# A change to a kernel

A Trainium2 kernel in raw Bass. Each change is traced through the code before it is run; then its result is given, and at the end why.

## The inputs

From the reference program:

~~~python
kernel_name = 'mk_flamingo_gated_d2_seqx_r4_70efb1'
~~~

The reference program's inputs, by name, type and shape:

~~~text
x: float32 [16, 256, 512]
ctx_2048: float32 [16, 256, 512]
g_xattn: float32 [2]
g_ffn: float32 [2]
L0_ffn_gate_w: float32 [2048, 512]
L0_ffn_up_w: float32 [2048, 512]
L0_ffn_down_w: float32 [512, 2048]
L1_xattn_decay: float32 []
L1_xattn_W_in: float32 [512, 512]
L1_xattn_b_in: float32 [512]
L1_xattn_W_out: float32 [512, 512]
L1_xattn_b_out: float32 [512]
L1_xattn_gamma: float32 [512]
L1_xattn_beta: float32 [512]
L1_ffn_gate_up_packed: int32 [2816, 64]
L1_ffn_gate_up_scales: float16 [4, 2816]
L1_ffn_down_packed: int32 [512, 176]
L1_ffn_down_scales: float16 [11, 512]
~~~

## The kernel

This version passes the check below. Parts that the changes do not touch are left out, as marked.

~~~python
from contextlib import ExitStack
import concourse.bass as bass
from concourse import mybir
from concourse.alu_op_type import AluOpType as ALU
F32 = mybir.dt.float32
F32R = mybir.dt.float32r
F16 = mybir.dt.float16
BF16 = mybir.dt.bfloat16
F8E5 = mybir.dt.float8e5
I32 = mybir.dt.int32
ACT = mybir.ActivationFunctionType
AX = mybir.AxisListType
P = 128
# ... lines 14 to 16 left out
WT_COLS = 3 * 512
CHUNK_TILES = 12
# ... lines 19 to 28 left out
        for lag, body in stages:
# ... lines 30 to 41 left out
def wait_item(eng, sem, n, back=0, per=1, of=None):
# ... lines 43 to 47 left out
def wait_slot(eng, sem, n, slot, slots, dmas=1):
# ... lines 49 to 51 left out
class Memory:
# ... lines 53 to 58 left out
    def sem(self, name):
        return self.ctx.enter_context(self.nc.semaphore(name))
    def sems(self, name, n):
        return [self.sem(f"{name}{i}") for i in range(n)]
def split_matmul(pe, out, stationary, moving, first, last):
    for n, (a, b) in enumerate(HIHI_HILO_LOHI):
        mm = pe.matmul(out, stationary[a], moving[b], start=first and n == 0, stop=last and n == 2)
    return mm
def ticks(n_ticks, stages):
    for t in range(n_ticks):
        for lag, count, body in stages:
            if 0 <= t - lag < count:
                body(t - lag)
def weight_place(W, i):
    c, kind, j = i // CHUNK_TILES, i % CHUNK_TILES // 4, i % 4
    at = kind * 512 + j * P
    return [w[:, c % 2, :, at:at + P] for w in W]
def attend(nc, io, shared, W):
    B, S, D = io["x"].shape
    ST, DB = S // P, D // P
    NX, NL, RING = 5, 4, 6
    NW = 2 * CHUNK_TILES
    NS = 512 // BLOCK
    with ExitStack() as ctx:
        m = Memory(nc, ctx)
        X = m.sbuf("x_tiles", [P, NX, ST, D])
        C = m.sbuf("ctx_tiles", [P, 2, ST, D])
        CT = m.sbuf("ctx_transposed", [P, DB, S])
        Q = m.sbuf("q", [P, ST, D])
        Qp = [m.sbuf(f"q_{s}", [P, ST, D], F32R) for s in ("hi", "lo")]
        Kp = [m.sbuf(f"k_{s}", [P, 2, ST, D], F32R) for s in ("hi", "lo")]
        Vp = [m.sbuf(f"vT_{s}", [P, 2, DB, S], F32R) for s in ("hi", "lo")]
        Ep = [m.sbuf(f"exp_{s}", [P, RING, D], F32R) for s in ("hi", "lo")]
        L = m.sbuf("w_tiles", [P, NL, 512])
# ... lines 93 to 109 left out
        cw_rows, summ = Q[0:2 * B, 0], Q[0:B, 1]
# ... lines 111 to 117 left out
        x_loaded, x_stored = m.sems("x_loaded", 3), m.sems("x_stored", 2)
        c_loaded, ct_loaded = m.sems("c_loaded", 2), m.sem("ct_loaded")
        w_loaded = m.sems("w_loaded", NL)
# ... lines 121 to 126 left out
        q_ready, qhi_ready, qlo_ready = m.sem("q_ready"), m.sem("qhi_ready"), m.sem("qlo_ready")
        khi_ready, klo_ready = m.sem("khi_ready"), m.sem("klo_ready")
        vhi_ready, vlo_ready = m.sem("vhi_ready"), m.sem("vlo_ready")
# ... lines 130 to 134 left out
        w_turned, w_hi, w_lo = m.sem("w_turned"), m.sem("w_hi"), m.sem("w_lo")
# ... lines 136 to 142 left out
        x_out = shared["x1"].rearrange("(b t p) d -> b p t d", p=P, t=ST)
        w_in = io["w_tiles"].rearrange("(i p) d -> i p d", p=P)
        gates, ident = shared["gates"], shared["ident"]
# ... lines 146 to 157 left out
        def _(sp):
            def load_x(n):
                if n >= NX:
                    sp.wait_ge(x_stored[(n - NX) % 2], loaded_at(n - NX, 2))
# ... lines 162 to 172 stand in the diff
                    sp.wait_ge(w_turned, i - NL + 1)
                sp.dma_start(L[:, i % NL], w_in[i]).then_inc(w_loaded[i % NL], 16)
            def const(dst, src, loaded=consts_loaded):
                sp.dma_start(dst, src).then_inc(loaded, 16)
# ... lines 177 to 183 left out
            load_w(0)
            load_w(1)
            load_ct(0)
            load_c(1)
            const(gates[:, 0:2], io["g_xattn"].rearrange("(a n) -> a n", a=1).to_broadcast([P, 2]))
            const(gates[:, 2:4], io["g_ffn"].rearrange("(a n) -> a n", a=1).to_broadcast([P, 2]))
            load_w(2)
            load_x(2)
            load_w(3)
            next_w = NL
            for t in range(T_ALL):
                while next_w < min(NW, w_first(t + 2)):
                    load_w(next_w)
                    next_w += 1
                if 3 <= t + 2 < B:
                    load_x(t + 2)
                if 1 <= t - 1 < B:
                    load_ct(t - 1)
# ... lines 202 to 208 stand in the diff
                if t == B // 2:
                    const(WinT[:], io["W_inT"].rearrange("(e p) n -> p e n", p=P), projections_loaded)
                    const(bin_[:], io["b_in"], projections_loaded)
# ... lines 212 to 214 left out
            sp.dma_start(shared["summary"], summ).then_inc(summary_stored, 16)
# ... lines 216 to 219 left out
        def _(pool):
            pool.memset(ident[:], 0.0).then_inc(const_order, 1)
            pool.memset(shared["minus_half"][:], -0.5).then_inc(const_order, 1)
# ... lines 223 to 227 left out
            def rstd_of(n):
# ... lines 229 to 234 left out
                own_wait(pool, shared["passed_pool"])
                pool.tensor_scalar(veps[:], mv[:, h, :, 1], LN_EPS, float(D), ALU.add, ALU.mult).then_inc(rstd_order, 1)
                pool.tensor_scalar(minus_mean[:], mv[:, h, :, 0], -1.0, None, ALU.mult).then_inc(rstd_order, 1)
                pool.wait_ge(rstd_order, n * 3 + 2)
                pool.tensor_tensor(rstd[:, h], veps[:], shared["minus_half"][:, 0:ST], ALU.pow).then_inc(rstd_order, 1)
                pool.wait_ge(rstd_order, n * 3 + 3)
                pool.tensor_tensor(shift[:, h], minus_mean[:], rstd[:, h], ALU.mult).then_inc(shift_ready, 1)
# ... lines 242 to 255 stand in the diff
                pool.tensor_tensor(w, w, A[:, i % 2], ALU.subtract).then_inc(w_sub, 1)
                pool.wait_ge(w_sub, i + 1)
                wb = w.rearrange("p (k i) -> p k i", i=BLOCK)
                pool.tensor_tensor(wb, wb, w_scale[:, i % NL].unsqueeze(2).to_broadcast([P, NS, BLOCK]),
                                   ALU.mult).then_inc(w_back, 1)
            rstd_of(0)
            for t in range(T_ALL):
# ... lines 263 to 268 left out
                if at_tick(t - 1, 1) is not None:
# ... lines 270 to 272 left out
                if at_tick(t, 0) is not None:
                    w_values(at_tick(t, 0))
        @block.scalar
        def _(act):
            act.wait_ge(consts_loaded, 16 * CONSTS)
            act.activation(gates[:], gates[:], ACT.Tanh).then_inc(gates_ready, 1)
            act.activation(keep[0:1, 1:2], keep[0:1, 0:1], ACT.Sigmoid).then_inc(keep_ready, 1)
            def k_hi(n):
# ... lines 281 to 283 left out
                    act.wait_ge(cw_added, n - 1)
                act.activation(Kp[0][:, h], C[:, h], ACT.Copy).then_inc(khi_ready, 1)
            def norm(n, t):
# ... lines 287 to 293 stand in the diff
                act.wait_ge(q_ready, (n + 1) * ST)
                if n:
                    act.wait_ge(scores_ready, n * DB)
                act.activation(Qp[0][:], Q[:], ACT.Copy).then_inc(qhi_ready, 1)
# ... lines 298 to 302 left out
            def e_hi(n, e):
                h, at = n % 2, n * DB + e
                act.wait_ge(rz_ready, n * 2 + e // 2 + 1)
                if at >= RING:
                    before, k = divmod(at - RING, DB)
# ... lines 308 to 311 left out
                act.activation(Ep[0][:, at % RING], pS[e][:], ACT.Copy, scale=rz[:, h, e:e + 1]).then_inc(ehi_ready, 1)
            def v_hi(n):
# ... lines 314 to 317 left out
                act.activation(Vp[0][:, h], CT[:], ACT.Copy).then_inc(vhi_ready, 1)
            def w_absolute(i):
# ... lines 320 to 322 left out
                act.activation(A[:, i % 2], L[:, i % NL], ACT.Abs, scale=ROUNDER_GAIN).then_inc(w_abs, 1)
            def w_high(i):
                act.wait_ge(w_turned, i + 1)
                act.activation(weight_place(W, i)[0], pT[:].rearrange("p (k i) -> p k i", i=P), ACT.Copy).then_inc(w_hi, 1)
            for t in range(T_ALL):
# ... lines 328 to 345 left out
                if at_tick(t, 0) is not None:
# ... lines 347 to 356 left out
        def _(dve):
# ... lines 358 to 363 left out
            def norm_aggregate(n):
                if n >= 2:
                    dve.wait_ge(shift_ready, n - 1)
                for k in range(ST):
                    dve.wait_ge(stats_ready, n * ST + k + 1)
                    own_wait(dve, shared["passed_dve"])
# ... lines 370 to 373 left out
            def inverse_sums(n, pair):
                h = n % 2
                dve.wait_ge(exps_ready, n * DB + pair * 2 + 2)
                own_wait(dve, shared["passed_dve"])
                dve.reciprocal(rz[:, h, pair * 2:pair * 2 + 2], zsum[:, h, pair * 2:pair * 2 + 2]).then_inc(rz_ready, 1)
            def e_lo(n, e):
                h, at = n % 2, n * DB + e
                dve.wait_ge(ehi_ready, at + 1)
                dve.scalar_tensor_tensor(out=Ep[1][:, at % RING], in0=pS[e][:], scalar=rz[:, h, e:e + 1],
                                         in1=Ep[0][:, at % RING].bitcast(F32), op0=ALU.mult,
                                         op1=ALU.subtract).then_inc(elo_ready, 1)
# ... lines 385 to 389 left out
            def w_values(i):
# ... lines 391 to 395 left out
                dve.tensor_scalar(scale, scale, 1.0 / FP8_MAX, SCALE_MIN, ALU.mult, ALU.max).then_inc(w_order, 1)
# ... lines 397 to 399 left out
                dve.tensor_tensor(w, w, rinv.unsqueeze(2).to_broadcast([P, NS, BLOCK]), ALU.mult).then_inc(w_order, 1)
            def w_round(i):
# ... lines 402 to 404 left out
                dve.tensor_tensor(L[:, i % NL], L[:, i % NL], A[:, i % 2], ALU.add).then_inc(w_front, 1)
            def w_low(i):
                hi, lo = weight_place(W, i)
                dve.wait_ge(w_hi, i + 1)
                dve.tensor_tensor(lo, pT[:].rearrange("p (k i) -> p k i", i=P), hi.bitcast(F32), ALU.subtract).then_inc(w_lo, 1)
# ... lines 410 to 414 left out
            dve.tensor_tensor_scan(row[:, ::-1], keep[0:1, 1:2].to_broadcast([1, S]), ones[0:1, 0:1].to_broadcast([1, S]),
                                   0.0, ALU.mult, ALU.add).then_inc(row_ready, 1)
            dve.wait_ge(weights_psum, 1)
            dve.tensor_scalar(wcol[:], pT[:, 0:ST], 1.0 / S, None, ALU.mult).then_inc(weights_ready, 1)
# ... lines 419 to 423 left out
            for k in range(ST):
                dve.tensor_tensor(wsel[:, k, 2 * B + 1:2 * B + 2], wcol[:, k:k + 1],
                                  wsel[:, k, 2 * B:2 * B + 1].bitcast(F32), ALU.subtract).then_inc(wsel_ready, 1)
# ... lines 427 to 429 left out
            for t in range(T_ALL):
# ... lines 431 to 437 left out
                if at_tick(t - 2, 1) is not None:
# ... lines 439 to 447 left out
                if at_tick(t, 0) is not None:
# ... lines 449 to 452 left out
                if at_tick(t, 0) is not None:
                    w_round(at_tick(t, 0))
                if at_tick(t - 1, 0) is not None:
                    w_low(at_tick(t - 1, 0))
                if at_tick(t, 1) is not None:
# ... lines 458 to 460 left out
                if at_tick(t, 1) is not None:
                    w_round(at_tick(t, 1))
                if t == B:
# ... lines 464 to 467 left out
                    dve.tensor_scalar(bw[:], bin_[:], sumw[:, 0:1], None, ALU.mult).then_inc(states_ready, 1)
# ... lines 469 to 472 left out
                    dve.tensor_tensor(cw[:], cw[:], halves[:, :, :, 1], ALU.add).then_inc(cw_ready, 1)
                    dve.wait_ge(states_psum, 1)
                    dve.wait_ge(states_ready, 1)
                    for e in range(DB):
                        dve.tensor_scalar(states[:, e], pC[:, e * B:(e + 1) * B], bw[:, e:e + 1], None, ALU.add).then_inc(states_ready, 1)
# ... lines 478 to 480 left out
        def _(pe):
            pe.wait_ge(row_ready, 1)
            for k in range(ST):
                mm = pe.matmul(pT[:, k:k + 1], row[0:1, k * P:(k + 1) * P], ones[0:1, 0:1], start=True, stop=True)
            mm.then_inc(weights_psum, 1)
            pe.wait_ge(weights_ready, 1)
            for k in range(ST):
                mm = pe.matmul(pT[:, 8:9], ones[:], wcol[:, k:k + 1], start=k == 0, stop=k == ST - 1)
# ... lines 489 to 496 stand in the diff
                    for k in range(ST):
                        mm = split_matmul(pe, pS[e][:], [x[:, h, k, e * P:(e + 1) * P] for x in Kp],
                                          [x[:, k] for x in Qp], k == 0, k == ST - 1)
                    mm.then_inc(scores_ready, 1)
            def weigh_ctx(n):
                h, at = n % 2, 2 * B - 2 * n
                if n == 0:
                    pe.wait_ge(wsel_ready, 1 + 2 * ST)
                for k in range(ST):
                    for part in (0, 1):
                        mm = pe.matmul(pC[0:2 * B, :], wsel[:, k, at:at + 2 * B], Kp[part][:, h, k],
                                       start=n == 0 and k == 0 and part == 0, stop=n == B - 1 and k == ST - 1 and part == 1)
# ... lines 509 to 515 stand in the diff
                    for k in range(ST):
                        if e == 0 and n:
                            pe.wait_ge(out_added, (n - 1) * ST + k + 1)
                        mm = split_matmul(pe, pO[k][:], [v[:, h, e, k * P:(k + 1) * P] for v in Vp],
                                          [x[:, at % RING] for x in Ep], e == 0, e == DB - 1)
                        if e == DB - 1:
                            mm.then_inc(out_ready, 1)
                    if e < DB - 1:
                        mm.then_inc(e_used, 1)
            def turn_w(i):
# ... lines 526 to 529 left out
                else:
                    pe.wait_ge(w_lo, i)
                for k in range(DB):
                    mm = pe.transpose(pT[:, k * P:(k + 1) * P], L[:, i % NL, k * P:(k + 1) * P], ident[:])
                mm.then_inc(w_turned, 1)
            for t in range(T_ALL):
# ... lines 536 to 539 left out
                if at_tick(t - 1, 0) is not None:
# ... lines 541 to 543 left out
                if at_tick(t - 1, 1) is not None:
                    turn_w(at_tick(t - 1, 1))
                if t == B:
                    pe.wait_ge(rows_ready, 1)
                    pe.wait_ge(w_lo, NW)
                    for e in range(DB):
                        mm = pe.transpose(pT[:, e * 2 * B:(e + 1) * 2 * B], cw_rows[:, e * P:(e + 1) * P], ident[0:2 * B, 0:2 * B])
                    mm.then_inc(cw_turned, 1)
                    pe.wait_ge(projections_loaded, 16 * 4)
                    pe.wait_ge(cw_ready, 2)
                    for e in range(DB):
                        for h in range(DB):
                            mm = pe.matmul(pC[:, e * B:(e + 1) * B], WinT[:, h, e * P:(e + 1) * P], cw[:, h], start=h == 0, stop=h == DB - 1)
                    mm.then_inc(states_psum, 1)
                    pe.wait_ge(states_ready, 1 + DB)
                    for e in range(DB):
                        pe.matmul(pT[0:B, :], states[:, e], WoutT[:, e], start=e == 0, stop=False)
                    pe.matmul(pT[0:B, :], ones[0:1, 0:B], bout[:], start=False, stop=True).then_inc(summary_psum, 1)
def mx_ffn(nc, io, shared, Ws):
# ... lines 563 to 571 stand in the diff
    with ExitStack() as ctx:
        m = Memory(nc, ctx)
        XR = m.sbuf("x_residual", [P, D])
        XE = m.sbuf("x_quantised", [P, 2, D])
        V = m.sbuf("h_quantised", [P, 2, 512])
        A, A_x, A_w = (m.sbuf(f"{n}_rounders", [P, 512], BF16) for n in ("h", "x", "w2"))
        XT = [m.sbuf(f"xT_{s}", [P, 2, DB, P], F32R) for s in ("hi", "lo")]
        HT = [m.sbuf(f"hT_{s}", [P, KB, P], F32R) for s in ("hi", "lo")]
        L = m.sbuf("w_tiles2", [P, NL, 512])
        stats, mv = m.sbuf("ln_stats2", [P, 6]), m.sbuf("mean_var2", [P, 2])
        veps, minus_mean = m.sbuf("var_eps2", [P, 1]), m.sbuf("minus_mean2", [P, 1])
        rstd, shift = m.sbuf("rstd2", [P, 1]), m.sbuf("minus_mean_rstd2", [P, 1])
        h_scale, x_scale, w_scale = m.sbuf("h_scales", [P, 2, NS]), m.sbuf("x_scales", [P, 2, NS]), m.sbuf("w_scales2", [P, NL, NS])
        rinv = m.sbuf("scale_inverses", [P, 3, NS])
        pG = [m.psum(f"pGate{i}") for i in range(2)]
# ... lines 587 to 593 stand in the diff
        rstd_order, shift_ready = m.sem("rstd_order2"), m.sem("shift_ready2")
        normed = m.sem("normed")
        x_order, x_abs, x_max, x_front, x_sub, x_deq = (m.sem(f"x2_{n}") for n in ("order", "abs", "max", "front", "sub", "deq"))
        x_turned, x_hi, x_lo = m.sem("x_turned"), m.sem("x_hi"), m.sem("x_lo")
        gu_ready, silu_ready, h_ready = m.sem("gate_up_ready"), m.sem("silu_ready"), m.sem("h_ready")
        h_order, h_abs, h_max, h_front, h_sub, h_deq = (m.sem(f"h2_{n}") for n in ("order", "abs", "max", "front", "sub", "deq"))
        h_turned, h_hi, h_lo = m.sem("h_turned"), m.sem("h_hi"), m.sem("h_lo")
        w_order, w_abs, w_max, w_front, w_sub, w_deq = (m.sem(f"w2_{n}") for n in ("order", "abs", "max", "front", "sub", "deq"))
        w_turned, w_hi, w_lo = m.sem("w2_turned"), m.sem("w2_hi"), m.sem("w2_lo")
        down_done, y_added = m.sem("down_done"), m.sem("y_added")
        block = ctx.enter_context(nc.Block())
# ... lines 605 to 615 stand in the diff
            dve.wait_ge(order, n * 4 + 1)
            dve.tensor_scalar(scale, scale, 1.0 / FP8_MAX, SCALE_MIN, ALU.mult, ALU.max).then_inc(order, 1)
            dve.wait_ge(order, n * 4 + 2)
            dve.reciprocal(inverse, scale).then_inc(order, 1)
            dve.wait_ge(order, n * 4 + 3)
            dve.tensor_tensor(Vb, Vb, inverse.unsqueeze(2).to_broadcast([P, NS, BLOCK]), ALU.mult).then_inc(order, 1)
        def quantise_round(dve, absolute, largest, front, n, V_, A_):
# ... lines 623 to 625 left out
            dve.tensor_tensor(V_, V_, A_, ALU.add).then_inc(front, 1)
        def quantise_back(pool, front, sub, deq, n, V_, A_, scale):
            Vb = V_.rearrange("p (k i) -> p k i", i=BLOCK)
            pool.wait_ge(front, n + 1)
            pool.tensor_tensor(V_, V_, A_, ALU.subtract).then_inc(sub, 1)
            pool.wait_ge(sub, n + 1)
            pool.tensor_tensor(Vb, Vb, scale.unsqueeze(2).to_broadcast([P, NS, BLOCK]), ALU.mult).then_inc(deq, 1)
        @block.sync
        def _(sp):
            def load_early(v):
                if v >= 2:
# ... lines 637 to 650 stand in the diff
                for part in (0, 1):
# ... lines 652 to 661 stand in the diff
                if n >= NL:
                    sp.wait_ge(w_turned, n - NL + 1)
                sp.dma_start(L[:, n % NL], w_in[i]).then_inc(w_loaded[n % NL], 16)
            load_early(0)
            load_early(1)
            load_w(FIRST_W)
            load_w(FIRST_W + 1)
            load_residual(0)
            for u in range(first, last):
                if u % 2 and 0 <= (u + 1) // 2 < NT:
# ... lines 672 to 691 stand in the diff
                mm.then_inc(turned, 1)
            def pX_free():
                if user:
                    pe.wait_ge(*user.pop())
            def turn_x(v):
                pe.wait_ge(x_deq, v + 1)
                pX_free()
                turn(pX, XE[:, v % 2], x_turned)
                user.append((x_lo, v + 1))
            def turn_w(i):
                n = i - FIRST_W
                pe.wait_ge(w_deq, n + 1)
                pX_free()
# ... lines 705 to 726 stand in the diff
                if u:
# ... lines 728 to 742 stand in the diff
                    turn_h(u - 3)
                if 0 <= u - 4 < NU:
                    down(u - 4)
                if u % 2 and 0 <= (u + 1) // 2 < NT:
                    turn_x((u + 1) // 2)
                if 0 <= u < NU:
                    gate_up(u)
                if w_at(u, 2) is not None:
                    turn_w(w_at(u, 2))
        @block.scalar
        def _(act):
            def silu(u):
                act.wait_ge(gu_ready, u + 1)
# ... lines 756 to 758 left out
            def h_high(u):
                act.wait_ge(h_turned, u + 1)
                if u:
                    act.wait_ge(down_done, u)
                act.activation(HT[0][:], pH[:].rearrange("p (k i) -> p k i", i=P), ACT.Copy).then_inc(h_hi, 1)
# ... lines 764 to 768 left out
            def norm(v):
                act.wait_ge(shift_ready, v + 1)
                act.activation(XE[:, v % 2], XE[:, v % 2], ACT.Identity, bias=shift[:, 0:1], scale=rstd[:, 0:1]).then_inc(normed, 1)
            def x_absolute(v):
                act.wait_ge(x_order, (v + 1) * 4)
                if v:
                    act.wait_ge(x_sub, v)
                act.activation(A_x[:], XE[:, v % 2], ACT.Abs, scale=ROUNDER_GAIN).then_inc(x_abs, 1)
# ... lines 777 to 783 stand in the diff
                n = i - FIRST_W
                act.wait_ge(w_order, (n + 1) * 4)
                if n:
                    act.wait_ge(w_sub, n)
                act.activation(A_w[:], L[:, n % NL], ACT.Abs, scale=ROUNDER_GAIN).then_inc(w_abs, 1)
            def w_high(i):
                act.wait_ge(w_turned, i - FIRST_W + 1)
                act.activation(weight_place(Ws[1], i)[0], pX[:].rearrange("p (k i) -> p k i", i=P), ACT.Copy).then_inc(w_hi, 1)
            for u in range(first, last):
                if 0 <= u - 1 < NU:
                    silu(u - 1)
                if w_at(u, 3) is not None:
                    w_high(w_at(u, 3))
                if 0 <= u - 3 < NU:
                    h_high(u - 3)
                if u % 2 and 0 <= (u + 3) // 2 < NT:
                    norm((u + 3) // 2)
                if 0 <= u - 1 < NU:
                    h_absolute(u - 1)
                if u % 2 and 0 <= (u + 1) // 2 < NT:
                    x_high((u + 1) // 2)
                if u % 2 and 0 <= (u + 3) // 2 < NT:
                    x_absolute((u + 3) // 2)
                if w_at(u, 0) is not None:
                    w_absolute(w_at(u, 0))
        @block.vector
        def _(dve):
            def norm_stats(v):
                dve.wait_ge(xe_loaded[v % 2], 16 * (v // 2 + 1))
                if v:
                    dve.wait_ge(shift_ready, v)
                dve.bn_stats(stats[:], XE[:, v % 2]).then_inc(stats_ready, 1)
                dve.wait_ge(stats_ready, v + 1)
                own_wait(dve, shared["passed_dve"])
                dve.bn_aggr(mv[:], stats[:]).then_inc(mv_ready, 1)
            def x_values(v):
                dve.wait_ge(normed, v + 1)
                quantise_front(dve, x_order, v, XE[:, v % 2], x_scale[:, v % 2], rinv[:, 1])
            def x_round(v):
                quantise_round(dve, x_abs, x_max, x_front, v, XE[:, v % 2], A_x[:])
            def x_low(v):
                dve.wait_ge(x_hi, v + 1)
                dve.tensor_tensor(XT[1][:, v % 2], pX[:].rearrange("p (k i) -> p k i", i=P),
                                  XT[0][:, v % 2].bitcast(F32), ALU.subtract).then_inc(x_lo, 1)
            def hidden(u):
                V_ = V[:, u % 2]
                dve.wait_ge(silu_ready, u + 1)
                dve.tensor_tensor(V_, V_, pU[u % 2][:], ALU.mult).then_inc(h_ready, 1)
# ... lines 832 to 835 left out
            def h_low(u):
                dve.wait_ge(h_hi, u + 1)
                dve.tensor_tensor(HT[1][:], pH[:].rearrange("p (k i) -> p k i", i=P), HT[0][:].bitcast(F32),
                                  ALU.subtract).then_inc(h_lo, 1)
            def w_values(i):
                n = i - FIRST_W
                dve.wait_ge(w_loaded[n % NL], 16 * (n // NL + 1))
                quantise_front(dve, w_order, n, L[:, n % NL], w_scale[:, n % NL], rinv[:, 2])
            def w_round(i):
                n = i - FIRST_W
                quantise_round(dve, w_abs, w_max, w_front, n, L[:, n % NL], A_w[:])
            def w_low(i):
                hi, lo = weight_place(Ws[1], i)
# ... lines 849 to 858 stand in the diff
                if 0 <= u - 1 < NU:
                    hidden(u - 1)
                if 0 <= u - 3 < NU:
                    h_low(u - 3)
                if 0 <= u - 1 < NU:
                    h_round(u - 1)
                if u % 2 == 0:
                    if 0 <= (u + 2) // 2 < NT:
# ... lines 867 to 879 stand in the diff
                    w_round(w_at(u, 1))
        @block.gpsimd
        def _(pool):
            def rstd_of(v):
# ... lines 884 to 887 left out
                own_wait(pool, shared["passed_pool"])
                pool.tensor_scalar(veps[:], mv[:, 1:2], LN_EPS, None, ALU.add).then_inc(rstd_order, 1)
                pool.tensor_scalar(minus_mean[:], mv[:, 0:1], -1.0, None, ALU.mult).then_inc(rstd_order, 1)
                pool.wait_ge(rstd_order, v * 3 + 2)
                pool.tensor_tensor(rstd[:], veps[:], shared["minus_half"][:, 0:1], ALU.pow).then_inc(rstd_order, 1)
                pool.wait_ge(rstd_order, v * 3 + 3)
                pool.tensor_tensor(shift[:], minus_mean[:], rstd[:], ALU.mult).then_inc(shift_ready, 1)
            for u in range(first, last):
                if 0 <= u - 1 < NU:
                    quantise_back(pool, h_front, h_sub, h_deq, u - 1, V[:, (u - 1) % 2], A[:], h_scale[:, (u - 1) % 2])
                if u % 2 == 0:
                    v = (u + 2) // 2
                    if 0 <= v < NT:
                        quantise_back(pool, x_front, x_sub, x_deq, v, XE[:, v % 2], A_x[:], x_scale[:, v % 2])
                    if 0 <= (u + 4) // 2 < NT:
                        rstd_of((u + 4) // 2)
                if w_at(u, 1) is not None:
                    n = w_at(u, 1) - FIRST_W
                    quantise_back(pool, w_front, w_sub, w_deq, n, L[:, n % NL], A_w[:], w_scale[:, n % NL])
def fp4_ffn(nc, io, shared, Wp, out):
    B = shared["summary"].shape[0]
    T, D = shared["x2"].shape
    F = io["fp4_inner"]
    DB, FB = D // P, F // P
    GT = 512 // P
    NG = T // (GT * P)
    GB = B // NG
    U = 2
    RING = 3
    USES = FB * DB + GT
    assert USES % RING == 0
    BLOCK_COLS = 2 * DB * P + D
    CH = 512
# ... lines 921 to 924 left out
    with ExitStack() as ctx:
# ... lines 926 to 932 left out
        Z = m.sbuf("z_group", [P, GT, D])
        summ = m.sbuf("summary_bc", [P, GB, D])
        gamma, beta = m.sbuf("gamma_bc", [P, D]), m.sbuf("beta_bc", [P, D])
        XT = [m.sbuf(f"x3T_{s}", [P, U, DB, GT * P], F32R) for s in ("hi", "lo")]
# ... lines 937 to 939 left out
        HT = [m.sbuf(f"h3_{s}", [P, 2, GT * P], F32R) for s in ("hi", "lo")]
# ... lines 941 to 946 left out
        pY = [m.psum(f"p3Y{i}") for i in range(GT)]
        shift_loaded = m.sem("shift_loaded")
        words_loaded, scales_loaded = m.sems("words_loaded", 2), m.sems("scales_loaded", 2)
# ... lines 950 to 955 left out
        x_loaded, stored = m.sems("x3_loaded", U), m.sems("x3_stored", U)
# ... lines 957 to 960 left out
        x_turned, x_hi, x_lo = m.sem("x3_turned"), m.sem("x3_hi"), m.sem("x3_lo")
        gu_ready, silu_ready, h_ready = m.sem("gu3_ready"), m.sem("silu3_ready"), m.sem("h3_ready")
        h_hi, h_lo, down_done = m.sem("h3_hi"), m.sem("h3_lo"), m.sem("down3_done")
        squared, meps_ready, rrms_ready, grms_ready = (m.sem(n) for n in ("squared", "meps_r", "rrms_r", "grms_r"))
        y_added = m.sem("y3_added")
        block = ctx.enter_context(nc.Block())
        gates, minus_half = shared["gates"], shared["minus_half"]
        x_in = shared["x2"].rearrange("(g t p) d -> g p t d", p=P, t=GT)
        x_out = out.rearrange("b (t p) d -> (b t) p d", p=P).rearrange("(g t) p d -> g p t d", t=GT)
        def gate_w(part, g, b, up):
            at = b * 2 * CH + g * P if part else b * BLOCK_COLS + (up * DB + g) * P
# ... lines 972 to 978 left out
        def parity(slot, b):
# ... lines 980 to 1000 left out
        def _(sp):
# ... lines 1002 to 1051 left out
        def _(dve):
# ... lines 1053 to 1158 left out
            def add_y(n, slot):
                wait_item(dve, rrms_ready, n)
                dve.tensor_scalar(grms[:], rrms[:], gates[:, 3:4], None, ALU.mult).then_inc(grms_ready, 1)
                wait_item(dve, grms_ready, n)
                for t in range(GT):
                    dve.scalar_tensor_tensor(out=X[:, slot, t], in0=pY[t][:], scalar=grms[:, t:t + 1], in1=X[:, slot, t],
                                             op0=ALU.mult, op1=ALU.add).then_inc(y_added, 1)
# ... lines 1166 to 1183 left out
        def _(pool):
# ... lines 1185 to 1208 left out
            def w_lo(i):
# ... lines 1210 to 1228 left out
        def _(act):
# ... lines 1230 to 1258 left out
            def w_hi(i):
# ... lines 1260 to 1278 left out
        def _(pe):
            def gate(n, slot, b, groups):
# ... lines 1281 to 1285 left out
                for g in groups:
# ... lines 1287 to 1291 left out
                    for part in (0, 1):
                        mm = pe.matmul(ring(b * DB + g)[:], gate_w(0, g, b, 0), XT[part][:, slot, g],
                                       start=part == 0, stop=part == 1)
                    mm.then_inc(group_ready, 1)
            def up(n, slot, b):
# ... lines 1297 to 1303 left out
                for g in range(DB):
                    mm = split_matmul(pe, pU[:], [gate_w(s, g, b, 1) for s in (0, 1)],
                                      [x[:, slot, g] for x in XT], g == 0, g == DB - 1)
                mm.then_inc(gu_ready, 1)
            def down(n, slot, b, tiles):
# ... lines 1309 to 1311 left out
                for t in tiles:
                    if b == 0:
                        wait_item(pe, y_added, n, back=1, per=GT, of=t)
                    mm = split_matmul(pe, pY[t][:], [x[:, h, t * P:(t + 1) * P] for x in HT],
# ... lines 1316 to 1318 left out
            def turn(n, slot):
                wait_item(pe, normed, n, per=3)
                for t in range(GT):
# ... lines 1322 to 1327 left out
                    for g in range(DB):
                        mm = pe.transpose(bank[:, g * P:(g + 1) * P], Z[:, t, g * P:(g + 1) * P], shared["ident"][:])
# ... lines 1330 to 1348 left out
def fp4_layer(nc, io, shared, out):
    D, F = shared["x2"].shape[1], io["fp4_inner"]
# ... lines 1351 to 1355 left out
def build(nc, io, out, debug=None):
    B, S, D = io["x"].shape
    T = B * S
    with ExitStack() as ctx:
        m = Memory(nc, ctx)
        shared = {
            "gates": m.sbuf("tanh_gates", [P, 4]), "ident": m.sbuf("identity", [P, P]),
            "minus_half": m.sbuf("minus_half", [P, 4]),
            **{f"passed_{e}": m.sem(f"passed_{e}") for e in ("sp", "dve", "pool")},
            "x1": nc.dram_tensor("x_after_attention", [T, D], F32, kind="Internal").ap(),
            "xm": nc.dram_tensor("x_after_half_ffn", [T, D], F32, kind="Internal").ap(),
            "x2": nc.dram_tensor("x_after_mx_ffn", [T, D], F32, kind="Internal").ap(),
            "xT": [nc.dram_tensor(f"x_quantisedT_{s}", [T // P, P, D], F32, kind="Internal").ap() for s in ("hi", "lo")],
            "summary": nc.dram_tensor("summary", [B, D], F32, kind="Internal").ap(),
        }
        with ExitStack() as weights:
            w = Memory(nc, weights)
            W = [[w.sbuf(f"mx_w{pair}_{s}", [P, 2, 4, WT_COLS], F32R, side="right") for s in ("hi", "lo")] for pair in range(1)]
# ... lines 1374 to 1377 left out
def kernel(**inputs):
# ... lines 1379 to 1382 left out
    D = a["x"].shape[-1]
# ... lines 1384 to 1413 left out
~~~

## The check

Each version is built for the chip and then run in the instruction-level simulator with its race detector on. The run must end, and the outputs must be finite and agree with the reference within bounds. A version can fail by a data race, a semaphore race, a deadlock, NaN or inf, wrong values, a read of memory that it has not written, or a refusal by the build. The simulator fills memory that was never written with NaN and refuses most reads of bytes that still belong to an earlier tile.

## Change 1, to the kernel above

~~~diff
--- before.py
+++ after.py
@@ -162,11 +162,11 @@
                 sp.dma_start(X[:, n % NX], x_in[n]).then_inc(x_loaded[n % 3], 16)
             def load_c(n):
                 if n >= 2:
-                    sp.wait_ge(klo_ready, n - 1)
+                    sp.wait_ge(klo_ready, (n - 1) * ST)
                 sp.dma_start(C[:, n % 2], c_in[n]).then_inc(c_loaded[n % 2], 16)
             def load_ct(n):
                 if n >= 1:
-                    sp.wait_ge(vlo_ready, n)
+                    sp.wait_ge(vlo_ready, n * 2)
                 sp.dma_start(CT[:], ct_in[n]).then_inc(ct_loaded, 16)
             def load_w(i):
                 if i >= NL:
@@ -202,7 +202,7 @@
                 if 2 <= t + 2 < B:
                     load_c(t + 2)
                 if t == B:
-                    sp.wait_ge(klo_ready, B)
+                    sp.wait_ge(klo_ready, B * ST)
                     const(WoutT, io["W_outT"].rearrange("(e p) n -> p e n", p=P), projections_loaded)
                 if 0 <= t - 2 < B:
                     store_x(t - 2)
@@ -242,14 +242,17 @@
             def k_lo(n):
                 h = n % 2
                 pool.wait_ge(khi_ready, n + 1)
-                pool.tensor_tensor(Kp[1][:, h], C[:, h], Kp[0][:, h].bitcast(F32), ALU.subtract).then_inc(klo_ready, 1)
+                for k in range(ST):
+                    pool.tensor_tensor(Kp[1][:, h, k], C[:, h, k], Kp[0][:, h, k].bitcast(F32), ALU.subtract).then_inc(klo_ready, 1)
             def q_lo(n):
                 pool.wait_ge(qhi_ready, n + 1)
-                pool.tensor_tensor(Qp[1][:], Q[:], Qp[0][:].bitcast(F32), ALU.subtract).then_inc(qlo_ready, 1)
+                for k in range(ST):
+                    pool.tensor_tensor(Qp[1][:, k], Q[:, k], Qp[0][:, k].bitcast(F32), ALU.subtract).then_inc(qlo_ready, 1)
             def v_lo(n):
                 h = n % 2
                 pool.wait_ge(vhi_ready, n + 1)
-                pool.tensor_tensor(Vp[1][:, h], CT[:], Vp[0][:, h].bitcast(F32), ALU.subtract).then_inc(vlo_ready, 1)
+                for half in (slice(0, 2), slice(2, 4)):
+                    pool.tensor_tensor(Vp[1][:, h, half], CT[:, half], Vp[0][:, h, half].bitcast(F32), ALU.subtract).then_inc(vlo_ready, 1)
             def w_values(i):
                 w = L[:, i % NL]
                 pool.wait_ge(w_front, i + 1)
@@ -287,7 +290,7 @@
                 h = n % 2
                 act.wait_ge(shift_ready, n + 1)
                 if n:
-                    act.wait_ge(qlo_ready, n)
+                    act.wait_ge(qlo_ready, n * ST)
                 act.activation(Q[:, t], X[:, n % NX, t], ACT.Identity, bias=shift[:, h, t:t + 1],
                                scale=rstd[:, h, t:t + 1]).then_inc(q_ready, 1)
             def q_hi(n):
@@ -489,8 +492,8 @@
             mm.then_inc(weights_psum, 1)
             def scores(n):
                 h = n % 2
-                pe.wait_ge(klo_ready, n + 1)
-                pe.wait_ge(qlo_ready, n + 1)
+                pe.wait_ge(klo_ready, (n + 1) * ST)
+                pe.wait_ge(qlo_ready, (n + 1) * ST)
                 for e in range(DB):
                     if n:
                         pe.wait_ge(elo_ready, (n - 1) * DB + e + 1)
@@ -509,7 +512,7 @@
                 mm.then_inc(cw_added, 1)
             def out(n):
                 h = n % 2
-                pe.wait_ge(vlo_ready, n + 1)
+                pe.wait_ge(vlo_ready, (n + 1) * 2)
                 for e in range(DB):
                     at = n * DB + e
                     pe.wait_ge(elo_ready, at + 1)
@@ -563,9 +566,17 @@
     D = shared["x1"].shape[1]
     T = shared["x1"].shape[0]
     NT, DB, KB = T // P, D // P, 512 // P
-    NV = 2 * NT
-    NU = 2 * NV
-    HALF = NU // 2
+    EARLY = NT // 2
+    visits = [(t, (0, 1)) for t in range(NT)]
+    visits += [(t, (2,)) for t in range(EARLY)] + [(t, (2, 3)) for t in range(EARLY, NT)] + [(t, (3,)) for t in range(EARLY)]
+    NV = len(visits)
+    units = [(v, c) for v, (_, chunks) in enumerate(visits) for c in chunks]
+    NU = len(units)
+    first_unit = [units.index((v, chunks[0])) for v, (_, chunks) in enumerate(visits)]
+    last_unit = [units.index((v, chunks[-1])) for v, (_, chunks) in enumerate(visits)]
+    visit_ending = {u: v for v, u in enumerate(last_unit)}
+    source_visit = [max((w for w in range(v) if visits[w][0] == t), default=None) for v, (t, _) in enumerate(visits)]
+    final_visit = [all(w <= v for w in range(NV) if visits[w][0] == t) for v, (t, _) in enumerate(visits)]
     NS = 512 // BLOCK
     FIRST_W, LAST_W = 2 * CHUNK_TILES, 4 * CHUNK_TILES
     NL = 2
@@ -587,7 +598,7 @@
         pU = [m.psum(f"pUp{i}") for i in range(2)]
         pY = [m.psum(f"pY{i}") for i in range(2)]
         pH, pX = m.psum("pHT"), m.psum("pXT")
-        xe_loaded, xr_loaded, xr_stored = m.sems("xe_loaded", 2), m.sem("xr_loaded"), m.sem("xr_stored")
+        xe_loaded, xr_loaded, xr_stored = m.sems("xe_loaded", 2), m.sems("xr_loaded", 2), m.sems("xr_stored", 2)
         xt_loaded, xt_stored = m.sems("xt_loaded", 2), m.sems("xt_stored", 2)
         w_loaded = m.sems("w2_loaded", NL)
         stats_ready, mv_ready = m.sem("stats_ready2"), m.sem("mv_ready2")
@@ -605,11 +616,17 @@
         gates, ident = shared["gates"], shared["ident"]
         w_in = io["w_tiles"].rearrange("(i p) d -> i p d", p=P)
         first, last = -4, NU + 6
-        def rows(v):
-            return slice(v % NT * P, (v % NT + 1) * P)
+        def rows(t):
+            return slice(t * P, (t + 1) * P)
+        def residual(v):
+            return XR[:] if v < NT else XE[:, v % 2]
+        def times(v):
+            return 16 * (v // 2 + 1)
+        W_SPAN = first_unit[NT + EARLY] - 4
+        w_base = {i: (i - FIRST_W) * W_SPAN // (LAST_W - FIRST_W) for i in range(FIRST_W, LAST_W)}
+        w_tile_at = {u: i for i, u in w_base.items()}
         def w_at(u, lag):
-            i = FIRST_W + (u - lag) // 2
-            return i if (u - lag) % 2 == 0 and FIRST_W <= i < LAST_W else None
+            return w_tile_at.get(u - lag)
         def quantise_front(dve, order, n, V_, scale, inverse):
             Vb = V_.rearrange("p (k i) -> p k i", i=BLOCK)
             dve.tensor_reduce(scale, Vb, AX.X, ALU.max, apply_absolute_value=True).then_inc(order, 1)
@@ -637,14 +654,20 @@
                     sp.wait_ge(x_turned, v - 1)
                 sp.dma_start(XE[:, v % 2], shared["x1"][rows(v), :]).then_inc(xe_loaded[v % 2], 16)
             def load_residual(v):
-                if v:
-                    sp.wait_ge(xr_stored, 16 * v)
+                if 1 <= v < NT:
+                    sp.wait_ge(xr_stored[(v - 1) % 2], times(v - 1))
+                elif v >= NT + 2:
+                    sp.wait_ge(xr_stored[v % 2], times(v - 2))
+                elif v >= NT:
+                    sp.wait_ge(x_turned, NT)
+                if v >= NT:
+                    sp.wait_ge(xr_stored[source_visit[v] % 2], times(source_visit[v]))
                 source = shared["x1"] if v < NT else shared["xm"]
-                sp.dma_start(XR[:], source[rows(v), :]).then_inc(xr_loaded, 16)
+                sp.dma_start(residual(v), source[rows(visits[v][0]), :]).then_inc(xr_loaded[v % 2], 16)
             def store_residual(v):
                 sp.wait_ge(y_added, v + 1)
-                target = shared["xm"] if v < NT else shared["x2"]
-                sp.dma_start(target[rows(v), :], XR[:]).then_inc(xr_stored, 16)
+                target = shared["x2"] if final_visit[v] else shared["xm"]
+                sp.dma_start(target[rows(visits[v][0]), :], residual(v)).then_inc(xr_stored[v % 2], 16)
             def spill(v):
                 sp.wait_ge(x_hi, v + 1)
                 sp.wait_ge(x_lo, v + 1)
@@ -652,10 +675,10 @@
                     sp.dma_start(shared["xT"][part][v].rearrange("p (k i) -> p k i", i=P), XT[part][:, v % 2].bitcast(F32))\
                         .then_inc(xt_stored[v % 2], 16)
             def reload(v):
-                sp.wait_ge(gu_ready, 2 * (v - 2) + 2)
+                sp.wait_ge(gu_ready, last_unit[v - 2] + 1)
                 sp.wait_ge(xt_stored[v % 2], 16 * NT)
                 for part in (0, 1):
-                    sp.dma_start(XT[part][:, v % 2].bitcast(F32), shared["xT"][part][v % NT].rearrange("p (k i) -> p k i", i=P))\
+                    sp.dma_start(XT[part][:, v % 2].bitcast(F32), shared["xT"][part][visits[v][0]].rearrange("p (k i) -> p k i", i=P))\
                         .then_inc(xt_loaded[v % 2], 16)
             def load_w(i):
                 n = i - FIRST_W
@@ -672,20 +695,24 @@
                     if (u + 1) // 2 + 2 < NT:
                         load_early((u + 1) // 2 + 2)
                     spill((u + 1) // 2)
-                if u % 2 == 0:
-                    if NT <= u // 2 + 1 < NV:
-                        reload(u // 2 + 1)
-                    if 0 <= (u - 6) // 2 < NV:
-                        store_residual((u - 6) // 2)
-                        if (u - 6) // 2 + 1 < NV:
-                            load_residual((u - 6) // 2 + 1)
-                    i = w_at(u, 2)
-                    if i is not None and i + NL < LAST_W:
-                        load_w(i + NL)
-            sp.wait_ge(xr_stored, 16 * NV)
+                v = visit_ending.get(u - 1)
+                if v is not None and NT <= v + 2 < NV:
+                    reload(v + 2)
+                v = visit_ending.get(u - 5)
+                if v is not None:
+                    store_residual(v)
+                    if v >= NT - 2 and v + 2 < NV:
+                        load_residual(v + 2)
+                    if v + 1 < NT:
+                        load_residual(v + 1)
+                i = w_at(u, 2)
+                if i is not None and i + NL < LAST_W:
+                    load_w(i + NL)
+            for parity in (0, 1):
+                sp.wait_ge(xr_stored[parity], times(NV - 2 + (NV + parity) % 2))
         @block.tensor
         def _(pe):
-            user = []
+            user, seen = [], set()
             def turn(target, source, turned):
                 for k in range(DB):
                     mm = pe.transpose(target[:, k * P:(k + 1) * P], source[:, k * P:(k + 1) * P], ident[:])
@@ -705,22 +732,23 @@
                 turn(pX, L[:, n % NL], w_turned)
                 user.append((w_lo, n + 1))
             def gate_up(u):
-                v, c = u // 2, u % 2
-                W = Ws[u // HALF]
-                if c == 0 and v < NT:
+                v, c = units[u]
+                W = Ws[c // 2]
+                if u == first_unit[v] and v < NT:
                     pe.wait_ge(x_hi, v + 1)
                     pe.wait_ge(x_lo, v + 1)
-                elif c == 0:
+                elif u == first_unit[v]:
                     pe.wait_ge(xt_loaded[v % 2], 32 * ((v - NT) // 2 + 1))
-                if u in (HALF, HALF + 1):
-                    pe.wait_ge(w_hi, (c + 1) * CHUNK_TILES)
-                    pe.wait_ge(w_lo, (c + 1) * CHUNK_TILES)
+                if c >= 2 and c not in seen:
+                    seen.add(c)
+                    pe.wait_ge(w_hi, (c - 1) * CHUNK_TILES)
+                    pe.wait_ge(w_lo, (c - 1) * CHUNK_TILES)
                 if u >= 2:
                     pe.wait_ge(h_ready, u - 1)
                 for out, at in ((pG[u % 2], 0), (pU[u % 2], 512)):
                     for k in range(DB):
                         mm = split_matmul(pe, out[:], [x[:, v % 2, k] for x in XT],
-                                          [w[:, c, k, at:at + 512] for w in W], k == 0, k == DB - 1)
+                                          [w[:, c % 2, k, at:at + 512] for w in W], k == 0, k == DB - 1)
                 mm.then_inc(gu_ready, 1)
             def turn_h(u):
                 pe.wait_ge(h_deq, u + 1)
@@ -728,15 +756,15 @@
                     pe.wait_ge(h_lo, u)
                 turn(pH, V[:, u % 2], h_turned)
             def down(u):
-                v, c = u // 2, u % 2
-                W = Ws[u // HALF]
+                v, c = units[u]
+                W = Ws[c // 2]
                 pe.wait_ge(h_hi, u + 1)
                 pe.wait_ge(h_lo, u + 1)
-                if c == 0 and v >= 2:
+                if u == first_unit[v] and v >= 2:
                     pe.wait_ge(y_added, v - 1)
                 for k in range(KB):
-                    mm = split_matmul(pe, pY[v % 2][:], [h[:, k] for h in HT], [w[:, c, k, 1024:1536] for w in W],
-                                      c == 0 and k == 0, c == 1 and k == KB - 1)
+                    mm = split_matmul(pe, pY[v % 2][:], [h[:, k] for h in HT], [w[:, c % 2, k, 1024:1536] for w in W],
+                                      u == first_unit[v] and k == 0, u == last_unit[v] and k == KB - 1)
                 mm.then_inc(down_done, 1)
             for u in range(first, last):
                 if 0 <= u - 3 < NU:
@@ -777,7 +805,7 @@
             def x_high(v):
                 act.wait_ge(x_turned, v + 1)
                 if v >= 2:
-                    act.wait_ge(gu_ready, 2 * (v - 2) + 2)
+                    act.wait_ge(gu_ready, last_unit[v - 2] + 1)
                     act.wait_ge(xt_stored[v % 2], 32 * (v // 2))
                 act.activation(XT[0][:, v % 2], pX[:].rearrange("p (k i) -> p k i", i=P), ACT.Copy).then_inc(x_hi, 1)
             def w_absolute(i):
@@ -849,10 +877,10 @@
                 dve.wait_ge(w_hi, i - FIRST_W + 1)
                 dve.tensor_tensor(lo, pX[:].rearrange("p (k i) -> p k i", i=P), hi.bitcast(F32), ALU.subtract).then_inc(w_lo, 1)
             def add_y(v):
-                dve.wait_ge(down_done, 2 * v + 2)
-                dve.wait_ge(xr_loaded, 16 * (v + 1))
-                dve.scalar_tensor_tensor(out=XR[:], in0=pY[v % 2][:], scalar=gates[:, 2:3],
-                                         in1=XR[:], op0=ALU.mult, op1=ALU.add).then_inc(y_added, 1)
+                dve.wait_ge(down_done, last_unit[v] + 1)
+                dve.wait_ge(xr_loaded[v % 2], times(v))
+                dve.scalar_tensor_tensor(out=residual(v), in0=pY[v % 2][:], scalar=gates[:, 2:3],
+                                         in1=residual(v), op0=ALU.mult, op1=ALU.add).then_inc(y_added, 1)
             for u in range(first, last):
                 if w_at(u, 3) is not None:
                     w_low(w_at(u, 3))
@@ -867,13 +895,13 @@
                         x_round((u + 2) // 2)
                     if 0 <= (u + 4) // 2 < NT:
                         norm_stats((u + 4) // 2)
-                    if 0 <= (u - 6) // 2 < NV:
-                        add_y((u - 6) // 2)
                 else:
                     if 0 <= (u + 3) // 2 < NT:
                         x_values((u + 3) // 2)
                     if 0 <= (u + 1) // 2 < NT:
                         x_low((u + 1) // 2)
+                if u - 5 in visit_ending:
+                    add_y(visit_ending[u - 5])
                 if w_at(u, 0) is not None:
                     w_values(w_at(u, 0))
                 if w_at(u, 1) is not None:
~~~

### Trace

1. The hunks, in order.
   - SP `load_c`, `load_ct` and the `t == B` wait: thresholds on `klo_ready` and `vlo_ready`.
   - Pool `k_lo`, `q_lo`, `v_lo`: one instruction becomes ST, ST and 2 pieces over `Kp[1]`, `Qp[1]`, `Vp[1]`.
   - ACT `norm`, PE `scores`, PE `out`: matching thresholds.
   - `mx_ffn` tables: `visits`, `units`, `first_unit`, `last_unit`, `source_visit`, `final_visit`.
   - Semaphores: `xr_loaded` and `xr_stored` become pairs.
   - `rows`, `residual`, `times`, and the weight timetable `w_base` behind `w_at`.
   - SP residual load and store, `reload`, loop and final waits.
   - PE `gate_up` and `down`: units, weights, `seen`, start/stop.
   - ACT `x_high`: `last_unit`. DVE `add_y`: `residual(v)`, checked for at every tick.

2. Attention counts. After item n, `klo_ready` is (n+1)·ST, `qlo_ready` is (n+1)·ST and `vlo_ready` is (n+1)·2.
   - `load_c(2)` waits 1·ST, which is item 0 finished in slot 0. `load_ct(1)` waits 2, which is item 0.
   - `norm(n)` waits n·ST; `scores(n)` and `out(n)` wait for all pieces of item n.
   - Do the two halves cover Vp? `w_high` views `pT` as DB blocks of 128 beside `pT[:, k * P:(k + 1) * P]`, and L has 512 columns, so DB = 4 and slices 0:2 and 2:4 cover it.
   - Each piece reads only what `khi_ready`, `qhi_ready` or `vhi_ready` already covers. No piece reads another's output, so the Trainium skill's GPSIMD warning, that consecutive Pool instructions are no barrier between cores, is not met here.
   - Any further wait on these semaphores in the lines left out cannot be checked. The printed ones agree.

3. Size of NT. In the old code tile 23 was turned at tick 46+2 = 48 and was needed by unit HALF+1 = 2·NT+1. PE runs `gate_up` before `turn_w`, so the passing code needs 2·NT+1 > 48, that is NT ≥ 24. NT = 32 serves as the example.
   - EARLY = 16. Visits 0..31 take (0,1); 32..47 take (2,); 48..63 take (2,3); 64..79 take (3,). NV = 80, NU = 128.
   - First units: visit 32 is 64, visit 48 is 80, visit 64 is 112. Each row tile meets chunks 0 to 3 exactly once.

4. Do two weight tiles fall on one tick and vanish from `w_tile_at`? W_SPAN = 80−4 = 76, and 76/24 = 3.17, so the bases are distinct: 0, 3, 6, 9, 12, ..., 72. At NT = 24 the span is 56 and the spacing 2.33, also distinct.
   - Tile 11 has base 34 and finishes at tick 37; chunk 2 is first used at unit 64.
   - Tile 23 has base 72 and finishes at tick 75; chunk 3 is first used at unit 81.
   - `gate_up` waits (c−1)·12, giving 12 for chunk 2 and 24 for chunk 3. Later units follow on the same PE stream, and `down` follows its own `gate_up`. `weight_place` and `w[:, c % 2 ...]` pick the same half.

5. Bases may now be odd, so `turn_w` can share a tick with `turn_x`. Does pX deadlock? Within odd tick u, PE runs `turn_x`, `gate_up(u)`, `turn_w`. The last waits for `x_lo` of that x tile.
   - ACT `x_high` and DVE `x_low` of tick u need `x_turned` from the same tick, issued earlier, and `gu_ready` up to u−1.
   - DVE work ahead of `x_low` needs ACT tick u and `turn_h(u-3)`, all before `turn_w`.
   - If `turn_w` is at u−1, `turn_x` at u waits for `w_lo`. `w_low` is the first DVE item of tick u, and its `w_high` stands behind only `silu(u-1)`. No cycle arises.
   - `load_w(i+2)` waits for `turn_w(i)` at base+2, while `w_values(i+2)` is at base+6 or later. `A_w` is guarded by `w_sub`, and the scale slot by `w_turned` through `w_loaded`.

6. XE as residual. Can load 32 overwrite XE while x work still uses it? It waits `x_turned >= NT`, and `turn_x` follows `x_deq`, which follows every norm, abs, round and back step on XE. Load 33 waits for the same count. The last `load_early` is v = 31, consumed before `x_turned` 32. From visit 34 on the guard is `xr_stored[v % 2] >= times(v - 2)`, the store out of that slot.

7. Residual timetable on SP.
   - Visit 30: store 30, load 32, load 31 (waits `xr_stored[0] >= times(30)` = 256).
   - Visit 31: store 31, load 33. Visit 32: store 32, load 34. Last: store 77, load 79.
   - Every visit is loaded once. `add_y(v)` runs at tick last_unit[v]+5, and its load is issued two ticks earlier or more, so DVE is not stuck on a later SP line.
   - `load_residual(31)` comes after load 32, whose wait on turned tile 31 (PE tick 61) is met well before SP tick 66.

8. Semaphore sharing. `xr_loaded[p]`: load v+2 comes after `y_added` of visit v, so the previous load has landed.
   - `xr_stored[1]`: stores 31 and 33 are the suspicious pair, since load 33 waits only `times(1)`. The next threshold not already met is load 35's `times(33)` = 272, which is all 17 increments of 16, so both must be complete.
   - `times(31)` is asked only by load 63, after it has waited `times(61)`. The skill's DMA page warns of a partial threshold filled by two DMAs; no such threshold exists here.
   - `xr_stored[0]`: store 32 follows load 31, which waited for store 30.

9. DRAM. Load 32 reads xm row tile 0 after `times(0)`, the store of visit 0. Visit 32 is not final, so it writes xm; visit 64 has source 32 and waits `times(32)`. Visits 48..63 are final and write x2, as are 64..79. Overwriting xm row 0 in store 32 follows `add_y(32)`, which waited for its load. The final waits are `times(78)` for parity 0 and `times(79)` for parity 1, covering all 80 stores.

10. XT reload. `reload(32)` at u = 62 waits `gu_ready >= 62` and `xt_stored[0] >= 16·32` = 512, which is 16 visits × 2 DMAs × 16. The last spill is at u = 61, ahead of it. `reload(64)` needs last_unit[62]+1 = 110, and PE waits 32·17: loads 32, 34, ..., 64 are 17. Visit parity equals tile parity as NT is even, and the index `visits[v][0]` is right. A one-unit visit gets its reload at least a tick ahead of its first unit.

11. PSUM. A one-chunk visit has first_unit = last_unit, so start is at k = 0 and stop at k = KB−1. Refill of `pY[v % 2]` waits `y_added >= v−1`, which is visit v−2 added. `add_y` waits `down_done >= last_unit[v]+1`. PE tick last+4 needs DVE tick last+3 in the one-chunk run, so no cycle. The operands of `add_y` are one PSUM tensor and one SBUF tensor, legal for VectorE.

12. Loop end: last = NU+6, so u reaches 133; the last `add_y` and store are at u = 127+5 = 132, inside. No buffer grows, and two semaphores are added. No fault was found. The riskiest new access is the load of residual 32 into XE, closed by `sp.wait_ge(x_turned, NT)`; next is the shared `xr_stored`, closed by full-count thresholds. The forecast is a pass, with some doubt left for waits in the lines left out.

Verdict before the run: it passes the check (chance of passing: 83 in 100).

### Result

The version passed the check. It also gave the right result on a Trainium2 chip.

## Why change 1 passed

A near version failed with a semaphore race:

~~~text
SemaphoreRace: DVE (I-14219) waits for semaphore $164 xr_loaded0 >= 256, which can be met by SP (I-3863) (incremented it to 256) and also by SP (I-3876) (incremented it to 272): on hardware the wait may pass after either.
~~~

From that version to this one:

~~~diff
--- before.py
+++ after.py
@@ -701,7 +701,7 @@
                 v = visit_ending.get(u - 5)
                 if v is not None:
+                    store_residual(v)
                     if v >= NT - 2 and v + 2 < NV:
                         load_residual(v + 2)
-                    store_residual(v)
                     if v + 1 < NT:
                         load_residual(v + 1)
~~~

`xr_loaded` became a pair, one semaphore per parity of v, and two visits of a parity share one. `add_y(v)` waits `dve.wait_ge(xr_loaded[v % 2], times(v))`, so the increment of load v+2 must be ordered after that wait or after the increment of load v.

In this version SP runs `store_residual(v)` before `load_residual(v + 2)`. The store opens with `sp.wait_ge(y_added, v + 1)`. That count needs `add_y(v)`, which has already passed its wait on `xr_loaded[v % 2]`.

The near version placed load v+2 first. With NT = 32, v = 30 is the first visit of that branch. `times(30)` is 16·16 = 256, the value in the message, and load 32 takes the semaphore to 272. Load 32 then waited only for `x_turned` and the store of visit 0, neither of which shows that load 30 has landed. Likely I-3863 is load 30 and I-3876 load 32.

The deciding rule is the message's: increments from two unordered DMAs could meet one wait. The Trainium skill's DMA page gives the same hazard for two DMAs in flight on one semaphore.

Not run: further on, the near order would also have SP wait at load 34 for `xr_stored[0]` to reach `times(32)` = 272 before issuing store 32, which supplies it.

The trace in hindsight. The forecast was right. Step 8 decided it: "load v+2 comes after `y_added` of visit v, so the previous load has landed", with step 7's order "store 30, load 32, load 31".

Step 12 ranked the XE overwrite and `xr_stored` as the riskiest, and left `xr_loaded` to that one sentence, though the near version failed there.

NT = 32 was only an example in step 3; the message's 256, equal to `times(30)` at v = NT − 2, supports it. Step 2 left open waits on `klo_ready`, `qlo_ready` and `vlo_ready` in lines left out; the pass settles them for the checker, and the separate chip run gave the right result.

To carry over. When a DMA completion semaphore is shared by alternate loads and a load is issued two visits ahead, check that SP first waits for something that proves the earlier load has landed or its consumer has passed its own wait.
